# A change to a kernel

A Trainium2 kernel in Tile. Each change is traced through the code before it is run; then its result is given, and at the end why.

## The kernel

This version passes the check below. Parts that the changes do not touch are left out, as marked.

~~~python
import math
from contextlib import ExitStack
import concourse.bass as bass
import concourse.tile as tile
from concourse import mybir
from concourse._compat import with_exitstack
from concourse.masks import make_identity
F32 = mybir.dt.float32
BF16 = mybir.dt.bfloat16
AF = mybir.ActivationFunctionType
ALU = mybir.AluOpType
AX = mybir.AxisListType
PSUM = bass.MemoryType.PSUM
P = 128
B, N, D = 32, 256, 128
T = B * N
TG = 4
GT = TG * P
NG = T // GT
QUAD = 4
EPS = 1e-5
H = 16
DH = D // H
ROWS = 32
HG = P // ROWS
NHG = H // HG
# ... lines 27 to 32 left out
class Net:
    def __init__(self, ctx, tc, w, out):
        self.tc, self.nc, self.w, self.out = tc, tc.nc, w, out
        nc = self.nc
        self.const = const = ctx.enter_context(tc.tile_pool(name="const", bufs=1))
        self.ident = const.tile([P, P], F32, name="ident")
        make_identity(nc, self.ident)
        self.eps = const.tile([P, 1], F32, name="eps")
        nc.gpsimd.memset(self.eps, EPS)
        self.xg = []
        x = w["x"]
        for g in range(NG):
            t = const.tile([P, TG, D], F32, name=f"x{g}")
            eng = nc.sync if g % 2 == 0 else nc.gpsimd
            eng.dma_start(out=t, in_=x[g * GT : (g + 1) * GT, :].rearrange("(t p) d -> p t d", p=P))
            self.xg.append(t)
# ... lines 49 to 58 left out
    def stats(self, pool, quad):
        nc = self.nc
        n = QUAD * TG
        mv = pool.tile([P, n, 2], F32, tag="mv", name=f"mv{quad}")
        for i in range(n):
            st = pool.tile([P, nc.vector.BN_STATS_DIM], F32, tag="st", bufs=4, name=f"st{quad}_{i}")
            nc.vector.bn_stats(st, self.xg[quad * QUAD + i // TG][:, i % TG, :])
            nc.vector.bn_aggr(mv[:, i, :], st)
        rstd = pool.tile([P, n], F32, tag="rstd", name=f"rstd{quad}")
        nc.scalar.activation(rstd, mv[:, :, 1], AF.Sqrt, bias=self.eps)
        nc.vector.reciprocal(rstd, rstd)
        return mv, rstd
    def normed(self, pool, psum, tag, g, mv, rstd, bufs=2):
        nc = self.nc
        xn = pool.tile([P, TG, D], F32, tag="xn", bufs=2, name=f"xn{g}")
        for t in range(TG):
            i = (g % QUAD) * TG + t
            nc.vector.tensor_scalar(
                xn[:, t, :], self.xg[g][:, t, :], mv[:, i, 0:1], rstd[:, i : i + 1], ALU.subtract, ALU.mult
            )
        ps = psum.tile([P, GT], F32, tag=tag, name=f"xnT_ps{g}")
        for t in range(TG):
            nc.tensor.transpose(ps[:, t * P : (t + 1) * P], xn[:, t, :], self.ident)
        xT = pool.tile([P, GT], F32, tag="xT", bufs=bufs, name=f"xT{g}")
        nc.scalar.copy(xT, ps)
        return xT
    def add_transposed(self, pool, psum, tag, g, yT):
        nc = self.nc
        ps = psum.tile([P, TG, D], F32, tag=tag, name=f"y_ps{g}")
        for t in range(TG):
            nc.tensor.transpose(ps[:, t, :], yT[:, t * P : (t + 1) * P], self.ident)
        nc.vector.tensor_add(self.xg[g], ps, self.xg[g])
    def value_tiles(self, pool, n):
        nc = self.nc
        tiles = []
        for i in range(2):
            va = pool.tile([P, n, H, ROWS], F32, name=f"va{i}")
            nc.gpsimd.memset(va, 0.0)
            nc.gpsimd.memset(va[:, :, :, DH : DH + 1], 1.0)
            tiles.append(va)
        return tiles
    def causal_attention(self, prep):
        nc, tc = self.nc, self.tc
        scale = 1.0 / math.sqrt(D)
        with (
            tc.tile_pool(name="a0w", bufs=1) as wp,
            tc.tile_pool(name="a0", bufs=2) as pool,
            tc.tile_pool(name="a0ps", bufs=2, space=PSUM) as psum,
        ):
            w_v = wp.tile([P, D], F32, name="w_v")
            m_all = wp.tile([P, H, D], F32, name="m_all")
            m_bias = wp.tile([P, H], F32, name="m_bias")
            c_w = wp.tile([P, H], F32, name="c_w")
# ... lines 112 to 115 left out
            mask = wp.tile([P, N], F32, name="mask")
            nc.gpsimd.memset(mask, 0.0)
            nc.gpsimd.affine_select(
                out=mask, in_=mask, pattern=[[-1, N]], compare_op=ALU.is_ge,
                fill=MASKED, base=P, channel_multiplier=1,
            )
            vas = self.value_tiles(wp, TG)
            w_p = self.load(wp, "wp")
            halves = []
            for i in range(2):
                half = [
                    pool.tile([P, HG, N], F32, tag=t, bufs=3, name=f"{n}{i}").rearrange("p h (l d) -> p (h l) d", l=2)
                    for t, n in (("p1", "wq"), ("pa", "wk"))
                ]
                for h in range(0, H // 2, HG):
                    for x, n, eng in zip(half, ("wq", "wk"), (nc.scalar, nc.sync)):
                        o = i * H // 2 + h
                        eng.dma_start(out=x[:, h : h + HG], in_=self.w[n][:, o : o + HG])
                halves.append(half)
            bk, bq = self.load(wp, "bk"), self.load(wp, "bq")
            nc.scalar.dma_start(out=w_v, in_=self.w["wv"])
            vecs = psum.tile([P, 3, H], F32, tag="pj", name="vecs")
            for h in range(0, H, HG):
                wq, wk = (x[:, h % (H // 2) : h % (H // 2) + HG] for x in halves[h // (H // 2)])
                ps = psum.tile([P, HG, D], F32, tag="s", bufs=3, name=f"m_ps{h}")
                for j in range(HG):
                    nc.tensor.matmul(ps[:, j], wq[:, j], wk[:, j], start=True, stop=True)
                nc.scalar.copy(m_all[:, h : h + HG], ps)
            for h in range(H):
                wq, wk = (x[:, h % (H // 2)] for x in halves[h // (H // 2)])
                nc.tensor.matmul(vecs[:, 0, h : h + 1], wk, bq[:, h : h + 1], start=True, stop=True)
                nc.tensor.matmul(vecs[:, 1, h : h + 1], wq, bk[:, h : h + 1], start=True, stop=True)
            bb = wp.tile([P, H], F32, name="bb")
            nc.vector.tensor_mul(bb, bq, bk)
            nc.tensor.matmul(vecs[:, 2], ones, bb, start=True, stop=True)
# ... lines 151 to 187 stand in the diff
                hs = slice(hg * HG, (hg + 1) * HG)
                lo = pool.tile([P, 2, HG], F32, tag="lo", bufs=3, name=f"lo_{name}")
                p0 = pool.tile([P, HG, P], F32, tag="p0", bufs=3, name=f"p0_{name}")
                p1 = pool.tile([P, HG, N], F32, tag="p1", bufs=3, name=f"p1_{name}")
                def masked(out, x, m, accum):
                    nc.vector.tensor_tensor_reduce(
                        out=out, in0=x, in1=m, scale=-scale, scalar=3e38, op0=ALU.add, op1=ALU.min, accum_out=accum
                    )
                s0 = psum.tile([P, HG, P], F32, tag="s", bufs=3, name=f"s0_{name}")
                for j in range(HG):
# ... lines 198 to 203 stand in the diff
                        nc.tensor.matmul(
                            s[:, l], tT[:, j + l, o + P : o + N], xT[:, o : o + N], start=True, stop=True
# ... lines 206 to 233 stand in the diff
                va = G["va"]
                for _, _, i, pa, pb in pair:
                    for k in range(2):
                        for j in range(HG):
                            nc.tensor.matmul(
                                av[j * ROWS : (j + 1) * ROWS, i, k * P :], va[:, 2 * i + k, hg * HG + j, :],
# ... lines 240 to 248 stand in the diff
                        nc.tensor.transpose(
                            o_ps[:, hg * HG : (hg + 1) * HG, :].rearrange("p h r -> p (h r)"),
                            oT[:, hg, (2 * i + k) * P : (2 * i + k + 1) * P],
                            self.ident,
                        )
# ... lines 254 to 306 stand in the diff
        self.gate_w, self.e_bias = self.load(keep, "gate_w", nc.gpsimd), self.load_row(keep, "e_bias")
        self.before = {}
        for m in (NE, ng):
            self.before[m] = keep.tile([P, m, m], F32, name=f"before{m}")
            nc.gpsimd.memset(self.before[m], 1.0)
            nc.gpsimd.affine_select(
                out=self.before[m], in_=self.before[m], pattern=[[1, m], [-1, m]], compare_op=ALU.is_gt,
                fill=0.0, base=0, channel_multiplier=0,
            )
        self.xt = [dram.tile([P, GT], F32, name=f"xt{g}") for g in range(NG)]
        self.rows = [dram.tile([NE, GT], F32, name=f"rows{g}") for g in range(NG)]
# ... lines 318 to 320 left out
    def preparation(self, quad, pool, psum, tag):
        nc = self.nc
        n = QUAD * TG
        ng = NE // NPG
        groups = range(quad * QUAD, (quad + 1) * QUAD)
        def tile_of(name, shape):
            return pool.tile(shape, F32, tag=name, name=f"{name}{quad}")
        mv, rstd = tile_of("rmv", [P, n, 2]), tile_of("rrstd", [P, n])
        s, c = tile_of("score", [P, n, NE]), tile_of("choice", [P, n, NE])
        wt = tile_of("wt", [P, n, NE])
        def statistics(g):
            for t in range(TG):
                st = pool.tile([P, nc.vector.BN_STATS_DIM], F32, tag="rst", bufs=2, name=f"rst{g}_{t}")
                nc.vector.bn_stats(st, self.xg[g][:, t, :])
                nc.vector.bn_aggr(mv[:, (g % QUAD) * TG + t, :], st)
# ... lines 336 to 354 stand in the diff
                    logits[:, t, :], xT[:, t * P : (t + 1) * P], self.gate_w, start=True, stop=True
                )
            part = slice((g % QUAD) * TG, (g % QUAD + 1) * TG)
            nc.scalar.activation(s[:, part], logits, AF.Tanh, scale=0.5)
        def compare(part, x, m, out, name):
            k = part.stop - part.start
            a = x[:, part].unsqueeze(3).to_broadcast([P, k, m, m])
            b = x[:, part].unsqueeze(2).to_broadcast([P, k, m, m])
            gt = pool.tile([P, k, m, m], F32, tag=f"gt{m}", name=f"gt{name}")
            nc.vector.tensor_tensor(gt, b, a, ALU.is_gt)
# ... lines 365 to 369 left out
        def best_groups():
            nc.vector.tensor_scalar(s, s, 0.5, 0.5, ALU.mult, ALU.add)
            nc.vector.tensor_add(c, s, self.e_bias.unsqueeze(1).to_broadcast([P, n, NE]))
            c4 = c.rearrange("p n (g e) -> p (n g) e", e=NPG)
            hi, lo = tile_of("rhi", [P, n * ng, 2]), tile_of("rlo", [P, n * ng, 2])
            nc.vector.tensor_tensor(hi, c4[:, :, 0:2], c4[:, :, 2:4], ALU.max)
            nc.vector.tensor_tensor(lo, c4[:, :, 0:2], c4[:, :, 2:4], ALU.min)
# ... lines 377 to 379 left out
            nc.vector.tensor_tensor(lom, lo[:, :, 0:1], lo[:, :, 1:2], ALU.max)
# ... lines 381 to 389 left out
        def weights(g):
            part = slice((g % QUAD) * TG, (g % QUAD + 1) * TG)
            rank = pool.tile([P, n, NE], F32, tag="rank", name=f"rank{g}")
            compare(part, c, NE, rank, f"e{g}")
            w = wt[:, part]
            nc.vector.scalar_tensor_tensor(w, rank[:, part], TOP_K - 0.5, s[:, part], ALU.is_lt, ALU.mult)
            tot = pool.tile([P, TG, 1], F32, tag="tot", name=f"tot{g}")
            nc.vector.tensor_reduce(tot, w, AX.X, ALU.add)
            nc.vector.tensor_scalar(tot, tot, 1e-20, None, ALU.add)
            nc.vector.reciprocal(tot, tot)
            nc.vector.scalar_tensor_tensor(w, w, SCALING, tot.to_broadcast([P, TG, NE]), ALU.mult, ALU.mult)
        def turned(g):
            ps = psum.tile([NE, GT], F32, tag=tag, name=f"wT_ps{g}")
            for t in range(TG):
                nc.tensor.transpose(ps[:, t * P : (t + 1) * P], wt[:, (g % QUAD) * TG + t, :], self.ident)
            wT = pool.tile([NE, GT], F32, tag="wT", name=f"wT{g}")
            nc.scalar.copy(wT, ps)
            nc.sync.dma_start(out=self.rows[g], in_=wT)
# ... lines 408 to 415 stand in the diff
        self.xc = [dram.tile([P, GT], F32, name=f"xc{g}") for g in range(NG)]
        self.rv = keep.tile([P, NG, TG], F32, name="rv")
        self.ra = keep.tile([P, NG, TG, 2, H], F32, name="ra")
        self.ends = keep.tile([P, 2, NG], F32, name="ends")
        self.flag = keep.tile([1, 1], mybir.dt.int32, name="flag")
    def survey(self, pool, psum, g):
        nc = self.nc
        mv = pool.tile([P, TG, 2], F32, tag="smv", name=f"smv{g}")
        xn = pool.tile([P, TG, D], F32, tag="sxn", bufs=1, name=f"sxn{g}")
        for t in range(TG):
            st = pool.tile([P, nc.vector.BN_STATS_DIM], F32, tag="sst", bufs=4, name=f"sst{g}_{t}")
            nc.vector.bn_stats(st, self.xg[g][:, t, :])
            nc.vector.bn_aggr(mv[:, t, :], st)
            nc.gpsimd.tensor_scalar(xn[:, t, :], self.xg[g][:, t, :], mv[:, t, 0:1], None, ALU.subtract)
        rv = self.rv[:, g]
        nc.vector.tensor_scalar(rv, mv[:, :, 1], EPS, None, ALU.add)
        nc.vector.reciprocal(rv, rv)
        ps = psum.tile([P, GT], F32, tag="w", name=f"xc_ps{g}")
        for t in range(TG):
            nc.tensor.transpose(ps[:, t * P : (t + 1) * P], xn[:, t, :], self.ident)
        xc = pool.tile([P, GT], F32, tag="sxc", name=f"sxc{g}")
        nc.scalar.copy(xc, ps)
        nc.sync.dma_start(out=self.xc[g], in_=xc)
        n2 = pool.tile([P, TG, 2 * H], F32, tag="sn2", name=f"sn2_{g}")
        for i in range(2):
            qk = psum.tile([P, 2, 2 * D], F32, tag="w", name=f"sqk{g}_{i}")
# ... lines 442 to 446 left out
            sq = pool.tile([P, 2, 2 * D], F32, tag="ssq", bufs=1, name=f"ssq{g}_{i}")
            nc.scalar.activation(sq, qk, AF.Square)
            nc.vector.tensor_reduce(
                n2[:, 2 * i : 2 * i + 2], sq.rearrange("p t (h d) -> p t h d", d=DH), AX.X, ALU.add
# ... lines 451 to 455 left out
        nc.vector.tensor_scalar(ra, n2, -1.0, 1.0, ALU.mult, ALU.add)
        nc.vector.reciprocal(ra, ra)
    def survey_result(self, pool, psum):
# ... lines 459 to 466 left out
        ps = psum.tile([1, P], F32, tag="w", name="flag_ps")
        nc.tensor.transpose(ps, least, self.ident)
        nc.vector.tensor_reduce(self.flag, ps, AX.X, ALU.min)
    def experts(self, prep):
        nc, tc = self.nc, self.tc
        NCH = NE * INTER // P
        w_g, w_u, w_d, s_g, s_u, s_d = (self.w_e[n] for n in ("w_g", "w_u", "w_d", "s_g", "s_u", "s_d"))
        with (
            tc.tile_pool(name="mo", bufs=2) as pool,
            tc.tile_pool(name="mops", bufs=2, space=PSUM) as psum,
        ):
            def fetched(g):
                xT = pool.tile([P, GT], F32, tag="xT", bufs=3, name=f"bxT{g}")
                nc.sync.dma_start(out=xT, in_=self.xt[g])
                wb = pool.tile([P, NCH, GT], F32, tag="wb", bufs=3, name=f"wb{g}")
                rows = self.rows[g].rearrange("(c e) t -> e c t", e=2)
                for c in range(0, NCH, 1 if g == 0 else NCH):
                    cs = slice(c, c + 1 if g == 0 else NCH)
                    for e in range(2):
                        nc.sync.dma_start(
                            out=wb[e * INTER : (e + 1) * INTER, cs], in_=rows[e, cs].partition_broadcast(INTER)
                        )
                return xT, wb
            pieces = self.preparation(NG // QUAD - 1, prep, psum, "w")
            ready = fetched(0)
            for g in range(NG):
                xT, wb = ready
                y_ps = psum.tile([P, GT], F32, tag="y", name=f"y_ps{g}")
                for c in range(NCH + 1):
                    if c == 1 and g + 1 < NG:
# ... lines 497 to 502 left out
                    g_ps = psum.tile([P, GT], F32, tag="g", name=f"g_ps{g}_{c}")
                    nc.tensor.matmul(g_ps[:m, :], wg, xT, start=True, stop=True)
                    u_ps = psum.tile([P, GT], F32, tag="u", name=f"u_ps{g}_{c}")
                    nc.tensor.matmul(u_ps[:m, :], wu, xT, start=True, stop=True)
                    act = pool.tile([P, GT], F32, tag="act", bufs=3, name=f"act{g}_{c}")
# ... lines 508 to 512 left out
                    if c % 2 == 1 and pieces:
                        pieces.pop(0)()
                yT = pool.tile([P, GT], F32, tag="yT", name=f"yT{g}")
                nc.scalar.copy(yT, y_ps)
# ... lines 517 to 519 left out
    def queue_after(self, ins, last):
        if last is not None:
            self.tc.add_manual_dep(
                ins.ins, last.ins.name,
# ... lines 524 to 527 left out
    def hyperbolic_attention(self):
# ... lines 529 to 533 left out
        with (
            tc.tile_pool(name="a1w", bufs=1) as wp,
            tc.tile_pool(name="a1", bufs=2) as pool,
            tc.tile_pool(name="a1ps", bufs=2, space=PSUM) as psum,
        ):
            w_qkv, w_o = self.load(wp, "w_qkv"), self.load(wp, "w_o")
            nc.vector.tensor_scalar(w_qkv[:, D : 2 * D], w_qkv[:, D : 2 * D], -4.0, None, ALU.mult)
            vas = []
            for i in range(3):
                va = wp.tile([P, 2, H, ROWS], F32, name=f"va{i}")
                nc.gpsimd.memset(va, 0.0)
                nc.gpsimd.memset(va[:, :, :, DH : DH + 1], 1.0)
                vas.append(va)
# ... lines 547 to 555 left out
            nc.vector.reduce_sum(
                row_of[:, 0:HG], self.ident.rearrange("p (h r) -> p h r", h=HG)[:, :, PART:USED], axis=AX.X
            )
            nc.vector.reduce_sum(only_b, row_of[:, 0:HG], axis=AX.X)
            nc.vector.tensor_scalar(only_a, only_b, -1.0, 1.0, ALU.mult, ALU.add)
            def front(b, xT):
                o = (b % 2) * N
                qk = psum.tile([P, 2, 2, D], F32, tag="m", name=f"qk{b}")
                v_ps = psum.tile([P, 2, D], F32, tag="m", name=f"v1_ps{b}")
                for t in range(2):
                    xt = xT[:, o + t * P : o + (t + 1) * P]
                    nc.tensor.matmul(qk[:, t, :, :], xt, w_qkv[:, 0 : 2 * D], start=True, stop=True)
                    nc.tensor.matmul(v_ps[:, t, :], xt, w_qkv[:, 2 * D :], start=True, stop=True)
                va = vas[b % 3]
                heads = qk.rearrange("p t s (h d) -> p t s h d", h=H)
                nc.vector.tensor_scalar(
                    qa[:, :, :, 0:DH], heads[:, :, 0], LIMIT, -LIMIT, ALU.min, ALU.max
                )
                nc.vector.tensor_scalar(
                    ka[:, :, :, 0:DH], heads[:, :, 1], 4 * LIMIT, -4 * LIMIT, ALU.min, ALU.max
                )
                nc.scalar.copy(va[:, :, :, 0:DH], v_ps.rearrange("p t (h d) -> p t h d", h=H))
                sq = pool.tile([P, 2, 2, H, DH], F32, tag="sq", bufs=1, name=f"sq{b}")
                for s, x in enumerate((qa, ka)):
                    nc.gpsimd.tensor_mul(sq[:, s], x[:, :, :, 0:DH], x[:, :, :, 0:DH])
                n2 = pool.tile([P, 2, 2, H], F32, tag="n2", bufs=1, name=f"n2_{b}")
                nc.vector.tensor_reduce(n2, sq, AX.X, ALU.add)
                nc.gpsimd.tensor_scalar(n2[:, 1], n2[:, 1], 1.0 / 16, None, ALU.mult)
                a = pool.tile([P, 2, 2, H], F32, tag="a", bufs=1, name=f"a{b}")
                pairs = [x.rearrange("p s t (g k i) -> p (s t g) k i", k=2, i=2) for x in (a, n2)]
                for k in range(2):
                    nc.gpsimd.tensor_scalar(
                        pairs[0][:, :, k], pairs[1][:, :, 1 - k], -1.0, 1.0, ALU.mult, ALU.add
                    )
                r = pool.tile([P, 2, 2, H], F32, tag="r", bufs=1, name=f"r{b}")
                nc.gpsimd.tensor_scalar(r, a, 0.0, 1e-19, ALU.is_equal, ALU.mult)
                nc.gpsimd.tensor_add(r, r, a)
                nc.vector.reciprocal(r, r)
# ... lines 594 to 598 left out
                nc.gpsimd.tensor_scalar(qa[:, :, :, 11:12], col(r, 0), -1.0, 0.0, ALU.mult, ALU.max)
                nc.gpsimd.tensor_scalar(qa[:, :, :, 12:13], col(a, 0), 0.0, FAR, ALU.is_ge, ALU.mult)
# ... lines 601 to 606 left out
            def turn(b):
                qA = pool.tile([P, NHG, N], F32, tag="qA", name=f"qA{b}")
                qB = pool.tile([P, NHG, N], F32, tag="qB", name=f"qB{b}")
                kT = pool.tile([P, NHG, N], F32, tag="kT", name=f"kT1_{b}")
                for x in (ka, qa):
                    for hg in range(0, NHG, 2):
                        ps = psum.tile([P, 2, N], F32, tag="m", name=f"T1_ps{b}_{hg}")
                        for j in range(2):
                            for t in range(2):
                                nc.tensor.transpose(
                                    ps[:, j, t * P : (t + 1) * P],
                                    x[:, t, (hg + j) * HG : (hg + j + 1) * HG, :].rearrange("p h r -> p (h r)"),
                                    self.ident,
                                )
                        if x is ka:
                            nc.vector.tensor_copy(kT[:, hg : hg + 2], ps)
                        else:
                            nc.scalar.mul(qA[:, hg : hg + 2], ps, only_a)
                            if hg:
                                nc.vector.tensor_scalar(qB[:, hg : hg + 2], ps, only_b, None, ALU.mult)
                            else:
                                nc.scalar.mul(qB[:, hg : hg + 2], ps, only_b)
                return qA, qB, kT
            def pair(b, hg, j, rows_of, tt):
# ... lines 631 to 652 left out
            def mix(b, hg, c, va, oT):
                av = psum.tile([P, N], F32, tag="m", name=f"av1_{b}_{hg}")
                for kc in range(2):
                    for j in range(HG):
                        nc.tensor.matmul(
                            av[j * ROWS : (j + 1) * ROWS, :], va[:, kc, hg * HG + j, :], c[:, j, kc, :],
                            start=kc == 0, stop=kc == 1,
                        )
                if hg % 2:
                    nc.vector.tensor_copy(oT[:, hg, :], av)
                else:
                    nc.scalar.copy(oT[:, hg, :], av)
            def merge(b, oT):
                g, t0 = b // 2, b % 2 * 2
                sa = pool.tile([P, 2, H, DH], F32, tag="sa", name=f"sa1_{b}")
# ... lines 668 to 678 left out
                sT_ps = psum.tile([P, N], F32, tag="m", name=f"sT1_ps{b}")
# ... lines 680 to 683 left out
                sT = pool.tile([P, N], F32, tag="sT", name=f"sT1_{b}")
                nc.scalar.copy(sT, sT_ps)
                pr = psum.tile([P, 2, D], F32, tag="m", name=f"pr1_{b}")
# ... lines 687 to 691 left out
            def statistics(quad):
                nonlocal acts
                n = QUAD * TG
                mv = pool.tile([P, n, 2], F32, tag="mv", name=f"mv{quad}")
                for i in range(n):
                    st = pool.tile([P, nc.vector.BN_STATS_DIM], F32, tag="st", bufs=4, name=f"st{quad}_{i}")
                    nc.vector.bn_stats(st, self.xg[quad * QUAD + i // TG][:, i % TG, :])
                    nc.vector.bn_aggr(mv[:, i, :], st)
                rstd = pool.tile([P, n], F32, tag="rstd", name=f"rstd{quad}")
                acts = self.queue_after(nc.scalar.activation(rstd, mv[:, :, 1], AF.Sqrt, bias=self.eps), acts)
                nc.vector.reciprocal(rstd, rstd)
                return mv, rstd
# ... lines 704 to 709 left out
            stat = statistics(0)
            va_of = {0: begin(0)}
            rows_of = turn(0)
            last = None
            for b in range(B + 1):
                tts, vs = [], []
                if b + 1 < B and (b + 1) % (2 * QUAD) == 0:
                    stat = statistics((b + 1) // (2 * QUAD))
                if last:
# ... lines 719 to 727 left out
                    oT = pool.tile([P, NHG, N], F32, tag="oT", bufs=1, name=f"oT1_{b - 1}")
# ... lines 729 to 748 left out
                if b < B:
                    last = (tts, vs)
                    rows_of = next_rows if b + 1 < B else None
    def far_attention(self):
        nc, tc = self.nc, self.tc
        w_qkv, w_o = self.w_qkv, self.w_o
        with (
            tc.tile_pool(name="a2w", bufs=1) as wp,
            tc.tile_pool(name="a2", bufs=2) as pool,
            tc.tile_pool(name="a2ps", bufs=2, space=PSUM) as psum,
        ):
            vas = []
            for i in range(3):
                va = wp.tile([P, 2, H, ROWS], F32, name=f"fva{i}")
# ... lines 763 to 769 left out
            rstd = wp.tile([P, NG, TG], F32, name="frstd")
# ... lines 771 to 805 left out
            def values(b):
                g, ts = chunks(b)
                v_ps = psum.tile([P, 2, D], F32, tag="m", name=f"fv_ps{b}")
                for t in range(2):
                    i = ts.start + t
                    nc.tensor.matmul(
                        v_ps[:, t], xcs[g][:, i * P : (i + 1) * P], w_qkv[:, 2 * D :], start=True, stop=True
                    )
                def scaled_values():
                    for t in range(2):
                        nc.scalar.mul(
                            vas[b % 3][:, t, :, 0:DH], v_ps[:, t].rearrange("p (h d) -> p h d", h=H),
                            rstd[:, g, ts.start + t : ts.start + t + 1],
                        )
                return scaled_values
            def turned(b, x, hg):
                ps = psum.tile([P, 2, N], F32, tag="m", name=f"fT_ps{b}_{hg}")
                for j in range(2):
                    for t in range(2):
                        nc.tensor.transpose(
                            ps[:, j, t * P : (t + 1) * P],
                            x[:, t, (hg + j) * HG : (hg + j + 1) * HG, :].rearrange("p h r -> p (h r)"),
                            self.ident,
                        )
                return ps
            def row_tiles(b):
                return [pool.tile([P, NHG, N], F32, tag=t, name=f"f{t}{b}") for t in ("qT", "kT")]
            def scores(b, hg, rows_of):
                qT, kT = rows_of
                tiles = [psum.tile([P, 2, 2, N], F32, tag="sc", bufs=3, name=f"fs{b}_{hg}_{i}") for i in range(2)]
                for kc in range(2):
                    for j in range(HG):
                        rows = slice(j * ROWS, (j + 1) * ROWS)
                        nc.tensor.matmul(
                            tiles[j // 2][:, j % 2, kc], kT[rows, hg, kc * P : (kc + 1) * P], qT[rows, hg],
                            start=True, stop=True,
                        )
                return tiles
# ... lines 844 to 847 left out
            def mixed(b, hg, c):
                av = psum.tile([P, N], F32, tag="m", name=f"fav{b}_{hg}")
                va = vas[b % 3]
# ... lines 851 to 857 left out
            def outputs(b, k, sa):
# ... lines 859 to 865 left out
                def divided():
                    rs = pool.tile([P, H, 1], F32, tag="rs", name=f"frs{b}_{k}")
                    nc.vector.reciprocal(rs, o_ps[:, :, DH : DH + 1])
                    nc.vector.tensor_mul(sa[:, k], o_ps[:, :, 0:DH], rs.to_broadcast([P, H, DH]))
# ... lines 870 to 877 left out
            def projected(b, sT):
                g, ts = chunks(b)
                pr = psum.tile([P, 2, D], F32, tag="m", name=f"fpr{b}")
                for k in range(2):
                    nc.tensor.matmul(pr[:, k, :], sT[:, k * P : (k + 1) * P], w_o, start=True, stop=True)
                x = self.xg[g][:, ts, :]
                return lambda: nc.vector.tensor_add(x, pr, x)
# ... lines 885 to 903 left out
            def run():
# ... lines 905 to 914 left out
                for b in range(B + 2):
# ... lines 916 to 920 left out
                        oTs[pv[2]] = pool.tile([P, NHG, N], F32, tag="oT", name=f"foT{pv[2]}")
                    if pp:
                        sa = pool.tile([P, 2, H, DH], F32, tag="sa", name=f"fsa{pp[2]}")
                        sT = pool.tile([P, N], F32, tag="sT", name=f"fsT{pp[2]}")
                    if b % 2 == 0 and b + 2 < B:
                        centred(b // 2 + 1)
                    def first(s):
                        if now:
                            tts.append(pool.tile([P, HG, 2, N], F32, tag="tt", bufs=6, name=f"ft{b}_{s}"))
                            vs.append(pool.tile([P, HG, 2, N], F32, tag="v", bufs=7, name=f"fv{b}_{s}"))
                            clamped(tiles[0], tts[s], vs[s], 0)
                    def second(s):
                        nonlocal tiles
                        if now:
                            old = tiles
                            if s + 1 < NHG:
                                tiles = scores(b, s + 1, rows_of)
                            elif ahead is not None:
                                tiles = scores(ahead, 0, next_rows)
                            clamped(old[1], tts[s], vs[s], 1)
# ... lines 941 to 1006 left out
    def feed_forward(self):
        nc, tc = self.nc, self.tc
        NCH = WIDTH // P
        with (
            tc.tile_pool(name="ffw", bufs=1) as wp,
            tc.tile_pool(name="ff", bufs=2) as pool,
            tc.tile_pool(name="ffps", bufs=2, space=PSUM) as psum,
        ):
            w1, b1, w2, b2 = (self.load(wp, n) for n in ("w1", "b1", "w2", "b2"))
            for g in range(NG):
                if g % QUAD == 0:
                    mv, rstd = self.stats(pool, g // QUAD)
                xT = self.normed(pool, psum, "m", g, mv, rstd)
# ... lines 1020 to 1035 left out
def tile_net(ctx: ExitStack, tc: tile.TileContext, w: dict[str, bass.AP], out: bass.AP):
    net = Net(ctx, tc, w, out)
    with (
        tc.tile_pool(name="keep", bufs=1) as keep,
        tc.tile_pool(name="keepdr", bufs=1, space=bass.MemoryType.DRAM) as dram,
    ):
        with tc.tile_pool(name="ew", bufs=1) as ew, tc.tile_pool(name="prep", bufs=1) as prep:
# ... lines 1043 to 1097 left out
~~~

## The check

Each version is built for the chip and then run in the instruction-level simulator with its race detector on. The run must end, and the outputs must be finite and agree with the reference within bounds. A version can fail by a data race, a semaphore race, a deadlock, NaN or inf, wrong values, a read of memory that it has not written, or a refusal by the build. The simulator fills memory that was never written with NaN and refuses most reads of bytes that still belong to an earlier tile. Tile gives a tile its slot at its first write; tiles of one tag take their slots in the order in which the code first writes them, while other ready work may be reordered; a deadlock over slots is found when the kernel is built. The race detector takes semaphore waits and drains, with what follows from them, as order. Queue order serves between TensorE's matmuls and transposes, except in the row-tile case below; on another engine it does not order a compute instruction's write after an earlier compute instruction's read, whatever the distance. It also counts as data races, when nothing orders them, two engines on one PSUM bank and 32-partition quadrant, reads included; two matmuls from different row tiles of one tiling mode into one bank and quadrant; and two Pool instructions in which different Q7 cores both read or both write the same 16 partitions, the cores being counted from each operand's start partition. A wait on an engine's compute instruction covers its earlier compute instructions. Most reads of SBUF or PSUM bytes last written under another tensor's name are refused, padding included.

## Change 1, to the kernel above

~~~diff
--- before.py
+++ after.py
@@ -151,37 +151,67 @@
             nc.vector.tensor_copy(m_bias, vecs[:, 0])
             nc.vector.tensor_copy(c_w, vecs[:, 1])
             nc.vector.tensor_copy(c_0, vecs[:, 2])
-            def group(g):
-                xT = self.normed(pool, psum, "pj", g, *stat)
+            stat = {}
+            def statistics(g):
+                q = g // QUAD
+                if q not in stat:
+                    stat[q] = [
+                        pool.tile([P, QUAD * TG] + x, F32, tag=n, name=f"{n}{q}") for n, x in (("mv", [2]), ("rstd", []))
+                    ]
+                for t in range(TG):
+                    st = pool.tile([P, nc.vector.BN_STATS_DIM], F32, tag="st", bufs=4, name=f"st{g}_{t}")
+                    nc.vector.bn_stats(st, self.xg[g][:, t, :])
+                    nc.vector.bn_aggr(stat[q][0][:, (g % QUAD) * TG + t, :], st)
+            def deviations(q):
+                mv, rstd = stat[q]
+                nc.scalar.activation(rstd, mv[:, :, 1], AF.Sqrt, bias=self.eps)
+                nc.vector.reciprocal(rstd, rstd)
+            def normed(g):
+                mv, rstd = stat[g // QUAD]
+                xn = pool.tile([P, TG, D], F32, tag="xn", bufs=2, name=f"xn{g}")
+                for t in range(TG):
+                    i = (g % QUAD) * TG + t
+                    nc.vector.tensor_scalar(
+                        xn[:, t, :], self.xg[g][:, t, :], mv[:, i, 0:1], rstd[:, i : i + 1], ALU.subtract, ALU.mult
+                    )
                 nc.gpsimd.tensor_add(
                     self.xg[g], self.xg[g], bp.unsqueeze(1).to_broadcast([P, TG, D])
                 )
+                oT = pool.tile([P, NHG, GT], F32, tag="oT", name=f"oT{g}")
+                groups[g] = {"g": g, "xn": xn, "va": vas[g % 2], "oT": oT}
+            def tokens(g):
+                ps = psum.tile([P, GT], F32, tag="pj", name=f"xnT_ps{g}")
+                for t in range(TG):
+                    nc.tensor.transpose(ps[:, t * P : (t + 1) * P], groups[g]["xn"][:, t, :], self.ident)
+                xT = groups[g]["xT"] = pool.tile([P, GT], F32, tag="xT", name=f"xT{g}")
+                nc.scalar.copy(xT, ps)
+            def values(g):
+                G = groups[g]
                 v_ps = psum.tile([P, TG, D], F32, tag="pj", name=f"v_ps{g}")
-                c_ps = psum.tile([P, TG, H], F32, tag="pj", name=f"c_ps{g}")
                 for t in range(TG):
-                    xt = xT[:, t * P : (t + 1) * P]
-                    nc.tensor.matmul(v_ps[:, t, :], xt, w_v, start=True, stop=True)
-                    nc.tensor.matmul(c_ps[:, t, :], xt, c_w, start=True, stop=True)
-                va = vas[g % 2]
+                    nc.tensor.matmul(v_ps[:, t, :], G["xT"][:, t * P : (t + 1) * P], w_v, start=True, stop=True)
                 nc.vector.tensor_add(
-                    va[:, :, :, 0:DH],
+                    G["va"][:, :, :, 0:DH],
                     v_ps.rearrange("p t (h d) -> p t h d", h=H),
                     bv.rearrange("p (h d) -> p h d", h=H).unsqueeze(1).to_broadcast([P, TG, H, DH]),
                 )
-                cs = pool.tile([P, TG, H], F32, tag="cs", name=f"cs{g}")
+            def constants(g):
+                G = groups[g]
+                c_ps = psum.tile([P, TG, H], F32, tag="pj", name=f"c_ps{g}")
+                for t in range(TG):
+                    nc.tensor.matmul(c_ps[:, t, :], G["xT"][:, t * P : (t + 1) * P], c_w, start=True, stop=True)
+                cs = G["cs"] = pool.tile([P, TG, H], F32, tag="cs", name=f"cs{g}")
                 nc.vector.tensor_add(cs, c_ps, c_0.unsqueeze(1).to_broadcast([P, TG, H]))
                 nc.vector.tensor_scalar(cs, cs, scale, None, ALU.mult)
-                oT = pool.tile([P, NHG, GT], F32, tag="oT", name=f"oT{g}")
-                return {"g": g, "xT": xT, "va": va, "cs": cs, "oT": oT}
-            def queries(G, hg):
-                tT = pool.tile([P, HG, GT], F32, tag="tT", bufs=3, name=f"tT{G['g']}_{hg}")
-                for j in range(HG):
+            def queries(G, hg, js):
+                if js[0] == 0:
+                    tTs[G["g"], hg] = pool.tile([P, HG, GT], F32, tag="tT", bufs=3, name=f"tT{G['g']}_{hg}")
+                for j in js:
                     h = hg * HG + j
                     ps = psum.tile([P, GT], F32, tag="pj", name=f"t_ps{G['g']}_{h}")
                     nc.tensor.matmul(ps, m_all[:, h], G["xT"], start=True, stop=True)
-                    nc.scalar.activation(tT[:, j], ps, AF.Identity, bias=m_bias[:, h : h + 1])
-                return tT
-            def scores(G, hg, i, tT):
+                    nc.scalar.activation(tTs[G["g"], hg][:, j], ps, AF.Identity, bias=m_bias[:, h : h + 1])
+            def scores(G, hg, i, tT, between):
                 name = f"{G['g']}_{hg}_{i}"
                 o = i * N
                 xT = G["xT"]
@@ -198,6 +228,7 @@
                     nc.tensor.matmul(s0[:, j], tT[:, j, o : o + P], xT[:, o : o + P], start=True, stop=True)
                 for j in range(HG):
                     masked(p0[:, j], s0[:, j], mask[:, P:], lo[:, 0, j : j + 1])
+                between[0]()
                 for j in range(0, HG, 2):
                     s = psum.tile([P, 2, N], F32, tag="s", bufs=3, name=f"s1_{name}_{j}")
                     for l in range(2):
@@ -206,28 +237,32 @@
                         )
                     for l in range(2):
                         masked(p1[:, j + l], s[:, l], mask, lo[:, 1, j + l : j + l + 1])
+                    between[1 + j // 2]()
                 cs = G["cs"][:, 2 * i : 2 * i + 2, hs]
                 nc.vector.tensor_sub(lo, lo, cs)
                 nc.vector.tensor_add(lo, lo, cs)
-                for j in range(HG):
-                    nc.scalar.activation(p0[:, j], p0[:, j], AF.Exp, bias=lo[:, 0, j : j + 1], scale=-1.0)
-                for j in range(HG):
-                    nc.scalar.activation(p1[:, j], p1[:, j], AF.Exp, bias=lo[:, 1, j : j + 1], scale=-1.0)
+                for j in range(0, HG, 2):
+                    for p, c in ((p0, 0), (p1, 1)):
+                        for l in (j, j + 1):
+                            nc.scalar.activation(
+                                p[:, l], p[:, l], AF.Exp, bias=lo[:, c, l : l + 1], scale=-1.0
+                            )
                 return p0, p1
             def turn(name, p0, p1):
                 pa = pool.tile([P, HG, N], F32, tag="pa", bufs=3, name=f"pa_{name}")
                 pb = pool.tile([P, HG, P], F32, tag="pb", bufs=3, name=f"pb_{name}")
-                for j in range(0, HG, 2):
+                def first(j, copy):
                     ps = psum.tile([P, 2, N], F32, tag="pT", name=f"pa_ps_{name}_{j}")
                     for l in range(2):
                         nc.tensor.transpose(ps[:, l, 0:P], p0[:, j + l], self.ident)
                         nc.tensor.transpose(ps[:, l, P:], p1[:, j + l, 0:P], self.ident)
-                    (nc.scalar.copy if j else nc.vector.tensor_copy)(pa[:, j : j + 2], ps)
-                ps = psum.tile([P, HG, P], F32, tag="pT", name=f"pb_ps_{name}")
-                for j in range(HG):
-                    nc.tensor.transpose(ps[:, j], p1[:, j, P:], self.ident)
-                nc.vector.tensor_copy(pb, ps)
-                return pa, pb
+                    copy(pa[:, j : j + 2], ps)
+                def second():
+                    ps = psum.tile([P, HG, P], F32, tag="pT", name=f"pb_ps_{name}")
+                    for j in range(HG):
+                        nc.tensor.transpose(ps[:, j], p1[:, j, P:], self.ident)
+                    nc.vector.tensor_copy(pb, ps)
+                return (pa, pb), (lambda: first(0, nc.vector.tensor_copy), lambda: first(2, nc.scalar.copy), second)
             def mix(pair):
                 G, hg = pair[0][:2]
                 av = psum.tile([P, 2, N], F32, tag="av", bufs=1, name=f"av{G['g']}_{hg}")
@@ -240,9 +275,9 @@
                                 pb[:, j] if k else pa[:, j], start=k == 0, stop=k == 1,
                             )
                 nc.scalar.copy(G["oT"][:, hg], av.rearrange("p i n -> p (i n)"))
-            def merge(G, i):
+            def divided(G, i):
                 g, oT = G["g"], G["oT"]
-                sa = pool.tile([P, 2, H, DH], F32, tag="sa", name=f"sa{g}_{i}")
+                sa = G["sa", i] = pool.tile([P, 2, H, DH], F32, tag="sa", name=f"sa{g}_{i}")
                 for k in range(2):
                     o_ps = psum.tile([P, H, ROWS], F32, tag="pj", name=f"o_ps{g}_{i}_{k}")
                     for hg in range(NHG):
@@ -254,53 +289,85 @@
                     rs = pool.tile([P, H, 1], F32, tag="rs", name=f"rs{g}_{i}_{k}")
                     nc.vector.reciprocal(rs, o_ps[:, :, DH : DH + 1])
                     nc.vector.tensor_mul(sa[:, k], o_ps[:, :, 0:DH], rs.to_broadcast([P, H, DH]))
-                sT_ps = psum.tile([P, N], F32, tag="pj", name=f"sT_ps{g}_{i}")
-                for k in range(2):
-                    nc.tensor.transpose(
-                        sT_ps[:, k * P : (k + 1) * P], sa[:, k].rearrange("p h d -> p (h d)"), self.ident
-                    )
-                sT = pool.tile([P, N], F32, tag="sT", name=f"sT{g}_{i}")
+            def turned_back(G):
+                sT_ps = psum.tile([P, GT], F32, tag="pj", name=f"sT_ps{G['g']}")
+                for i in range(2):
+                    for k in range(2):
+                        nc.tensor.transpose(
+                            sT_ps[:, (2 * i + k) * P : (2 * i + k + 1) * P],
+                            G["sa", i][:, k].rearrange("p h d -> p (h d)"), self.ident,
+                        )
+                sT = G["sT"] = pool.tile([P, GT], F32, tag="sT", bufs=1, name=f"sT{G['g']}")
                 nc.scalar.copy(sT, sT_ps)
-                pr = psum.tile([P, 2, D], F32, tag="pj", name=f"pr{g}_{i}")
-                for k in range(2):
-                    nc.tensor.matmul(pr[:, k, :], sT[:, k * P : (k + 1) * P], w_p, start=True, stop=True)
-                x = self.xg[g][:, 2 * i : 2 * i + 2, :]
+            def projected(G):
+                pr = psum.tile([P, TG, D], F32, tag="pj", name=f"pr{G['g']}")
+                for t in range(TG):
+                    nc.tensor.matmul(pr[:, t, :], G["sT"][:, t * P : (t + 1) * P], w_p, start=True, stop=True)
+                x = self.xg[G["g"]]
                 nc.vector.tensor_add(x, pr, x)
-            stat = self.stats(pool, 0)
             units = [(g, hg, i) for g in range(NG) for hg in range(NHG) for i in range(2)]
-            groups, tTs = {0: group(0)}, {}
-            tTs[0, 0] = queries(groups[0], 0)
-            turned, scored, pieces = [], None, []
-            for n in range(len(units) + 2):
+            per = NHG * 2
+            last = len(units)
+            groups, tTs, pieces, pair = {}, {}, [], []
+            at = [[] for _ in range(last + 2)]
+            for g in range(1, NG):
+                for f, n in ((normed, 7), (tokens, 6), (values, 4), (constants, 2)):
+                    at[g * per - n].append(lambda f=f, g=g: f(g))
+            for g in range(QUAD, NG):
+                at[g // QUAD * QUAD * per - 12 + g % QUAD].append(lambda g=g: statistics(g))
+            for q in range(1, NG // QUAD):
+                at[q * QUAD * per - 8].append(lambda q=q: deviations(q))
+            for g in range(NG - 1):
+                n = (g + 1) * per
+                at[n + 2].append(lambda g=g: divided(groups[g], 0))
+                at[n + 4].append(lambda g=g: divided(groups[g], 1))
+                at[n + 6].append(lambda g=g: turned_back(groups[g]))
+                at[n + 8].append(lambda g=g: projected(groups[g]))
+                if (g + 1) % QUAD == 0:
+                    at[n + 8].append(lambda g=g: pieces.extend(self.preparation(g // QUAD, prep, psum, "pj")))
+            def step(n, scored):
+                later = units[n + 2] if n + 2 < last else None
+                if later:
+                    queries(groups[later[0]], later[1], (2 * later[2], 2 * later[2] + 1))
+                half, between = None, (lambda: None,) * 3
+                if scored:
+                    G, hg, i, p0, p1 = scored
+                    half, between = turn(f"{G['g']}_{hg}_{i}", p0, p1)
+                new = None
+                if n < last:
+                    g, hg, i = units[n]
+                    new = (groups[g], hg, i, *scores(groups[g], hg, i, tTs[g, hg], between))
+                else:
+                    for f in between:
+                        f()
+                if len(pair) == 2:
+                    mix(pair)
+                    pair.clear()
+                if half:
+                    pair.append((G, hg, i, *half))
+                for f in at[n]:
+                    f()
                 if pieces:
                     pieces.pop(0)()
-                later = units[n + 4] if n + 4 < len(units) else None
-                if later and later[1:] == (0, 0):
-                    if later[0] % QUAD == 0:
-                        stat = self.stats(pool, later[0] // QUAD)
-                    groups[later[0]] = group(later[0])
-                new, half = None, None
-                if n < len(units):
-                    g, hg, i = units[n]
-                    new = (groups[g], hg, i, *scores(groups[g], hg, i, tTs[g, hg]))
-                if scored:
-                    G, hg, i, p0, p1 = scored
-                    half = (G, hg, i, *turn(f"{G['g']}_{hg}_{i}", p0, p1))
-                later = units[n + 2] if n + 2 < len(units) else None
-                if later and later[2] == 0:
-                    tTs[later[:2]] = queries(groups[later[0]], later[1])
-                if len(turned) == 2:
-                    mix(turned)
-                    if turned[0][1] == NHG - 1:
-                        for i in range(2):
-                            merge(turned[0][0], i)
-                        g = turned[0][0]["g"]
-                        if (g + 1) % QUAD == 0 and g + 1 < NG:
-                            pieces += self.preparation(g // QUAD, prep, psum, "pj")
-                    turned = []
-                if half:
-                    turned.append(half)
-                scored = new
+                return new
+            for g in range(QUAD):
+                statistics(g)
+            deviations(0)
+            normed(0)
+            tokens(0)
+            for js in ((0, 1), (2, 3)):
+                queries(groups[0], 0, js)
+            values(0)
+            constants(0)
+            scored = None
+            with tc.manual_schedule(engines={mybir.EngineType.PE}):
+                for n in range(last + 2):
+                    scored = step(n, scored)
+                G = groups[NG - 1]
+                for i in range(2):
+                    divided(G, i)
+                turned_back(G)
+                projected(G)
     def routing_tiles(self, keep, dram):
         nc = self.nc
         ng = NE // NPG
@@ -336,19 +403,23 @@
         def deviations():
             nc.scalar.activation(rstd, mv[:, :, 1], AF.Sqrt, bias=self.eps)
             nc.vector.reciprocal(rstd, rstd)
-        def scored(g):
-            xn = pool.tile([P, TG, D], F32, tag="rxn", name=f"rxn{g}")
+        parts = {}
+        def normed(g):
+            xn = parts["xn"] = pool.tile([P, TG, D], F32, tag="rxn", name=f"rxn{g}")
             for t in range(TG):
                 i = (g % QUAD) * TG + t
                 nc.gpsimd.tensor_scalar(
                     xn[:, t, :], self.xg[g][:, t, :], mv[:, i, 0:1], rstd[:, i : i + 1], ALU.subtract, ALU.mult
                 )
+        def tokens(g):
             ps = psum.tile([P, GT], F32, tag=tag, name=f"rxT_ps{g}")
             for t in range(TG):
-                nc.tensor.transpose(ps[:, t * P : (t + 1) * P], xn[:, t, :], self.ident)
-            xT = pool.tile([P, GT], F32, tag="rxT", name=f"rxT{g}")
+                nc.tensor.transpose(ps[:, t * P : (t + 1) * P], parts["xn"][:, t, :], self.ident)
+            xT = parts["xT"] = pool.tile([P, GT], F32, tag="rxT", name=f"rxT{g}")
             nc.scalar.copy(xT, ps)
             nc.sync.dma_start(out=self.xt[g], in_=xT)
+        def scored(g):
+            xT = parts["xT"]
             logits = psum.tile([P, TG, NE], F32, tag=tag, name=f"logits{g}")
             for t in range(TG):
                 nc.tensor.matmul(
@@ -408,8 +479,9 @@
         def each(f):
             return [lambda g=g: f(g) for g in groups]
         return [
-            *each(statistics), deviations, *each(scored), best_groups,
-            *(f for g in groups for f in ((lambda g=g: weights(g)), (lambda g=g: turned(g)))),
+            *each(statistics), deviations,
+            *(lambda f=f, g=g: f(g) for g in groups for f in (normed, tokens, scored)), best_groups,
+            *(lambda f=f, g=g: f(g) for g in groups for f in (weights, turned)),
         ]
     def survey_tiles(self, keep, dram):
         self.w_qkv, self.w_o = self.load(keep, "w_qkv", self.nc.sync), self.load(keep, "w_o", self.nc.sync)
~~~

### Trace

1. Hunks in order.
 - Attention prologue: `group`, with the driver's calls of `self.stats`, is split into `statistics`, `deviations`, `normed`, `tokens`, `values`, `constants`. Tags mv, rstd, st, xn, oT, xT, cs; PSUM "pj".
 - `queries` takes `js` and fills half of a tT tile.
 - `scores` calls three `between` closures and reorders the Exp calls.
 - `turn` returns tiles and closures: pa, pb, "pT".
 - `merge` becomes `divided`, `turned_back`, `projected`: sa, sT now [P, GT] with bufs=1, "pj".
 - The driver becomes `at[...]` lists and `step`, under `tc.manual_schedule` for PE.
 - `preparation`: `scored` is split in three through the dict `parts`, and the returned list is longer.

2. Constants: T = 8192, GT = 512, NG = 16, H = 16, HG = 4, NHG = 4. So `per` = 8, `last` = 128, `at` has 130 entries, and the steps are 0 to 129. For g = 1: normed at 1, tokens at 2, values at 4, constants at 6. For g = 15: 113, 114, 116, 118. For g = 14 the projection sits at 120 + 8 = 128, which is in range. Group 15's tail is issued after the loop, and its last mix comes at step 129 (step 5).

3. Are statistics complete before use? Quad 1: `at[... - 12 + g % QUAD]` gives steps 20 to 23, deviations at 24, normed(4) at 25. Each `statistics(g)` writes four of the 16 mv entries, so `mv[:, :, 1]` is wholly written when Sqrt reads it. The statistics read xg before `nc.gpsimd.tensor_add` adds bp, which follows in normed. Quad 0 runs before the loop in that same order. The mv and rstd tags have two slots, and quad 2's mv (step 52) follows quad 0's last reader, normed(3) at step 17.

4. Queries: at step n `later = units[n + 2]`, with `js` equal to (0, 1) when i is 0 and (2, 3) when i is 1. Step 6 makes (1, 0) heads 0 and 1, step 7 heads 2 and 3, and step 8 scores them; xT(1) comes from step 2. Group 0's first tT is built before the loop, and step 0 takes units[2] = (0, 1, 0). At steps 126 and up `later` is None. tT has three slots: a tile written from step m is last read at m + 3, and the third tile after it starts at m + 6.

5. Does the pipeline of turn and mix lose or overrun a tile? Step 1 turns unit 0, step 2 unit 1. Step 3 turns unit 2 (third pa slot), then mixes (0, 1), clears and appends. Step 4 turns unit 3 into the slot that mix freed. In general the pair (m, m + 1) is mixed at m + 3. Step 128 has n equal to `last`, so the `else` runs the closures for unit 127, and step 129 mixes (126, 127). p0 and p1 of unit n are last read in step n + 1, and their slot is retaken at n + 3. All three closures run, with j = 0 and 2 giving `between[1]` and `between[2]`, so pa's halves and pb are written before mix reads them.

6. Group buffers. `values(g)` writes vas[g % 2] at 8g - 4; the last mix of g - 2 is at 8(g - 1) + 1 = 8g - 7. xT(g) is written at 8g - 6, and xT(g - 2) is last read at 8g - 9. cs(g) at 8g - 2 likewise. oT(g) is first written by mix at 8g + 3; oT(g - 2) is last read by divided at 8(g - 1) + 4 = 8g - 4. All are covered by two slots.

7. Tail tiles: sa for i = 0 and 1 are written at n + 2 and n + 4 and read at n + 6; the next group's sa starts at n + 10. With bufs=1, sT(g) is read by projected at n + 8 and sT(g + 1) is written at n + 14. `turned_back` fills all four 128-column parts of sT_ps, which is one 2 KiB bank. The first divided, at n + 2, follows the last mix at n + 1. Space does not grow: sT goes from two 1 KiB slots to one 2 KiB slot.

8. PSUM: pj 2, s 3, pT 2 and av 1 make 8 banks, and the new pj tiles fit a bank each. Several start=True matmuls share a bank in v_ps, c_ps and pr, but each group is one matmul on its own columns. The Trainium skill's PSUM page says the flag clears bits and not data, so finished columns stay. In av, i = 0 finishes both k before i = 1 starts in that quadrant, so no open sum loses its bits.

9. Can PE in code order deadlock on slots? Every pj, pT and s tile is evacuated by a ScalarE or VectorE instruction in the same function, before the next tile of its tag needs that slot. Those evacuations need only earlier code: tT's slot waits on earlier scores, va on an earlier mix, pa on an earlier mix. The turn transposes in step n need the Exps of step n - 1. Code order is thus itself a feasible order with slots in first-write order, so the earliest unfinished instruction can always proceed. The body of `manual_schedule` is not shown.

10. Pieces: the list now holds 4 + 1 + 12 + 1 + 8 = 26, against 18 before. It is extended at step 40, after the projection of g = 3 in the same list, and drained by step 65; then from 72 to 97. The third extension comes at 104, and steps 104 to 129 give exactly 26 pops. Nothing remains, so `turned(11)` is issued and rows[11] is written.

11. In `experts` the same list is popped once per odd c. Is 26 too many before `fetched(12)`? INTER fills half of 128 partitions, and NE is not printed. Old `turned(12)` was piece 12 and had to be popped before g = 11's fetch at c == 1, so the passing code needs more than one pop per g. With two per g, 22 pops precede that fetch, and new `turned(12)` is piece 20. For `fetched(13)`, 24 pops against piece 22; for 14, 26 against 24; for 15, all done. xt comes from tokens, earlier still.

12. `parts` is overwritten per g, but normed, tokens, scored run consecutively for each g, so tokens reads its own xn and scored its own xT. The lambdas bind f and g as defaults. `(lambda: None,) * 3` is a three-entry tuple. In step 0 `half` is None, so the unset G is not touched.

13. Values: Exp pairs `p[:, l]` with `lo[:, c, l]`, c = 0 for p0 and 1 for p1, and covers l = 0 to 3. projected adds pr [P, TG, D] into xg[g] after bp was added. preparation reads xg after the projections of its four groups.

14. Weighing: no fault was found. The riskiest new access is the read of rows[12] in `fetched(12)` behind the longer piece list, closed by `*(lambda f=f, g=g: f(g) for g in groups for f in (weights, turned))` putting turned(12) at piece 20. The other margin, the last prepared quad inside attention, is closed by `range(last + 2)`. The remaining doubt is the unseen manual schedule. The forecast is a pass.

Verdict before the run: it passes the check (chance of passing: 85 in 100).

### Result

The version read memory that it had not written, or went out of bounds.

~~~text
RuntimeError: Attempt to read data for psum tensor av15_3_10972 (id: 1266) accessed memory that's potentially conflicting with
  - av15_2_10906 (line 268, id: 1260)
~~~

## Trying a fix

The message says that a read of `av15_3`, the last mix of group 15, met bytes last written as `av15_2`, the mix before it in the one "av" slot. In `step`, `G, hg, i, p0, p1 = scored` names the turned unit, but the change appends it only after `g, hg, i = units[n]` has rebound `hg` and `i` to the next unit. Step 127 therefore appends unit 126 with `i` = 1. In step 128, `n` equals `last`, nothing is rebound, and unit 127 also gets `i` = 1. Step 129 writes only `av[:, 1]`, and the copy reads both halves. Earlier pairs carry 1 and 0 exchanged: no unwritten bytes, but wrong values. The repair must fix the labels before the rebinding, right after `turn`, which cures every pair.

~~~diff
--- before.py
+++ after.py
@@ -334,4 +334,5 @@
                     G, hg, i, p0, p1 = scored
                     half, between = turn(f"{G['g']}_{hg}_{i}", p0, p1)
+                    half = (G, hg, i, *half)
                 new = None
                 if n < last:
@@ -345,5 +346,5 @@
                     pair.clear()
                 if half:
-                    pair.append((G, hg, i, *half))
+                    pair.append(half)
                 for f in at[n]:
                     f()
~~~

Each pair now carries its own `hg` with `i` = 0 and 1, so the last mix writes both halves of `av15_3`, and every earlier mix joins each unit to its own values and columns. No tile, slot or instruction count changes for the other pairs. The remaining risk is a race or wrong value that the early stop hid, in the later phases or the longer piece list. The trace's counts there hold, so a pass is likely. Chance of passing: 86 in 100.

The patched version passed the check.

The pass bears out the rebinding of `i` as the fault; the patched version was not run on a chip. `hg` is rebound too, but does no harm here: `mix` takes it from `pair[0]` alone, and that unit shares its `hg` with the next one. The try's word that the trace's counts hold rests, for `experts`, on lines left out: the value of `NE` and lines 497 to 502. The patch cures it by fixing the labels when the unit is turned, adds no order and gives up nothing of the change. Other names in `g, hg, i = units[n]` and its uses would do as well. Both hunks are needed together.

## Why change 1 failed

What decides is the check's rule that most reads of bytes last written under another tensor's name are refused, the ScalarE copy of `av` included. With `bufs=1`, the unwritten half of the last av tile still holds the mix before it. The old driver was protected because it made its scores first, then unpacked `scored` and built `half` in one block.

By the code a chip would go wrong too (not run): in every earlier pair probabilities meet the other batch element's values.

The trace in hindsight. Step 5 stopped short. What it says of the tiles pa and pb and of the steps holds, but it did not follow the labels stored with them. Between `G, hg, i, p0, p1 = scored` and `pair.append((G, hg, i, *half))` stands `g, hg, i = units[n]`; running steps 1, 2, 127 and 128 with real values of `i` gives 1, 0, 1, 1.

Step 12 looked at the same function for an unset `G` and missed the rebound `hg` and `i`.

Step 8's "i = 0 finishes both k before i = 1 starts" is false of the failing version: the order is 1 then 0, and at the end 1 twice. Its point about open sums survives, since each tuple finishes its own k = 0 and k = 1.

Step 13 checked values without the indices that `mix` uses. Step 14 found no fault and left the unseen manual schedule as the remaining doubt, while the fault stood in printed lines; the patched version passes with that schedule unchanged.

To carry over. When a change delays use of loop indices in a software-pipelined function, trace each name from its unpacking to its use and look for a rebinding between them. Run the drain trips too, where the rebinding branch is skipped and the labels change.
